# A change to a kernel

A Trainium2 kernel in raw Bass. Each change is traced through the code before it is run; then its result is given, and at the end why.

## The inputs

From the reference program:

~~~python
kernel_name = 'mk_early_fusion_d1_tok_img1024_r4_79979d'
~~~

The reference program's inputs, by name, type and shape:

~~~text
x: float32 [16, 3, 96, 96]
txt: float32 [16, 77, 256]
L0_tok_W: float32 [768, 256]
L0_tok_b: float32 [256]
L0_tok_cls_token: float32 [1, 1, 256]
L0_tok_pos_embedding: float32 [1, 37, 256]
L0_tok_gamma: float32 [256]
L0_tok_beta: float32 [256]
L0_attn_W_dq: float32 [128, 256]
L0_attn_W_uq: float32 [256, 128]
L0_attn_W_dkv: float32 [128, 256]
L0_attn_W_uk: float32 [256, 128]
L0_attn_W_uv: float32 [256, 128]
L0_attn_W_o: float32 [256, 256]
L0_ffn_w_gate: float32 [1024, 256]
L0_ffn_w_up: float32 [1024, 256]
L0_ffn_w_down: float32 [256, 1024]
~~~

## The kernel

This version passes the check below. Parts that the changes do not touch are left out, as marked.

~~~python
from contextlib import ExitStack
import concourse.bass as bass
from concourse import mybir
F32 = mybir.dt.float32
BF16 = mybir.dt.bfloat16
ALU = mybir.AluOpType
ACT = mybir.ActivationFunctionType
AX_X = mybir.AxisListType.X
P = 128
BATCH = 16
PAIRS = BATCH // 2
PATCH = 16
SIDE = 6
NPATCH = SIDE * SIDE
IMG = NPATCH + 1
TXT = 77
T = IMG + TXT
E = 256
EK = E // P
PK = 3 * PATCH * PATCH // P
B_AT = 64
ROWS = B_AT + IMG
HEADS = 16
HS = E // HEADS
LAT = 128
BANKS = 4
HPB = HEADS // BANKS
PARTS = 3
COPIES = 8
SHIFT = P - T
INNER = 1024
IK = INNER // P
HALF = INNER // 2
EPS = 1e-5
TINY = 1e-5
QMAX = 127.0
MAGIC = 1.5 * 2.0 ** 23
NEG = -1e30
def fusion_kernel(nc, patches, txt, tok_w, tok_b, cls, pos, gamma, beta, w_dq, w_uqT, w_dkv, w_uk,
                  w_uv, w_oT, w_gateT, w_upT, w_downT, identity, masks, out):
    with ExitStack() as ctx:
        def sb(name, shape, dt=F32):
            return ctx.enter_context(nc.sbuf_tensor(name, shape, dt))
        def psum(name, shape):
            return ctx.enter_context(nc.psum_tensor(name, shape, F32))
        def sem(name):
            return ctx.enter_context(nc.semaphore(name))
        ident = sb("ident", [P, P])
        ident_h = sb("ident_h", [P, P], BF16)
        picks = sb("picks", [P, BANKS + 1, P], BF16)
        mask_sb = sb("mask_sb", [P, 2, T], BF16)
        maxmask = sb("maxmask", [P, 2, HPB, T], BF16)
        w_emb = sb("w_emb", [P, PK, E])
        tokbias = sb("tokbias", [P, E])
        posrow = sb("posrow", [P, E])
# ... lines 56 to 58 left out
        uqT_sb = sb("uqT_sb", [P, E])
        dkv_sb = sb("dkv_sb", [P, E])
        uk_sb = sb("uk_sb", [P, EK, LAT])
        uv_sb = sb("uv_sb", [P, EK, LAT])
# ... lines 63 to 65 left out
        w_qkv = sb("w_qkv", [P, EK, 3 * E])
        wg_f = sb("wg_f", [P, EK * INNER])
        wu_f = sb("wu_f", [P, EK * INNER])
        wd_f = sb("wd_f", [P, IK * E])
        wg = sb("wg", [P, EK, INNER], BF16)
        wu = sb("wu", [P, EK, INNER], BF16)
        wd = sb("wd", [P, IK, E], BF16)
        ones = sb("ones", [P, P])
        eps_t = sb("eps_t", [P, 2])
        w_abs = sb("w_abs", [P, 4])
        w_mean = sb("w_mean", [P, 4])
        w_inv = sb("w_inv", [P, 4])
        w_fac = sb("w_fac", [P, 4])
        nhalf = sb("nhalf", [P, 2])
        h = sb("h", [P, BATCH, E])
        pat = sb("pat", [P, PK, ROWS])
        emb = sb("emb", [P, E])
        embn = sb("embn", [P, E])
        e_st = sb("e_st", [P, 6])
# ... lines 85 to 94 left out
        rest = sb("rest", [P, 2, 2 * E])
        stT = sb("stT", [P, 2, 2, 8 * T + SHIFT], BF16)
        vone = sb("vone", [P, 2, HEADS, HS + 1])
        nmax = sb("nmax", [P, HEADS])
        nmax_r = sb("nmax_r", [P, HEADS])
        nmax_p = sb("nmax_p", [P, HPB, BANKS, PARTS], BF16)
        prob = sb("prob", [P, BANKS, 4, T])
        rsum = sb("rsum", [P, HEADS])
        y = sb("y", [P, E])
# ... lines 104 to 114 left out
        ga = sb("ga", [P, 2, HALF])
        hid = sb("hid", [P, INNER])
        hq = sb("hq", [P, INNER])
        hqb = sb("hqb", [P, INNER], BF16)
        hT = sb("hT", [P, IK, T], BF16)
        res = sb("res", [P, 2, E])
        S_ps = psum("S_ps", [P, BANKS, 512])
        G_ps = psum("G_ps", [P, 512])
        U_ps = psum("U_ps", [P, 512])
        M0 = psum("M0", [P, 512])
        M1 = psum("M1", [P, 512])
        fT_ps = G_ps[:, :].bitcast(BF16)
        D_ps = U_ps[:, 0:E]
        emb_ps = M0[:, 0:E]
        St_ps = S_ps[:].rearrange("p j n -> p (j n)").bitcast(BF16).rearrange("p (j n) -> p j n", j=BANKS)
        M1_h = M1[:, :].bitcast(BF16)
        Y_ps = M0[:, 0:HEADS * (HS + 1)].rearrange("p (h d) -> p h d", h=HEADS)
        ld_const = sem("ld_const")
        ld_tok = sem("ld_tok")
        ld_row = sem("ld_row")
        ld_attn = sem("ld_attn")
        ld_ffn = sem("ld_ffn")
        ld_txt = sem("ld_txt")
        ld_pat = sem("ld_pat")
        stored = sem("stored")
        set_dve = sem("set_dve")
        set_pool = sem("set_pool")
        zero_rows = sem("zero_rows")
        wq_ps = sem("wq_ps")
        wq_sb = sem("wq_sb")
        keff_ps = sem("keff_ps")
        keff_sb = sem("keff_sb")
        wkv_ps = sem("wkv_ps")
        wkv_sb = sem("wkv_sb")
        wabs = sem("wabs")
        wsum = sem("wsum")
        wscale = sem("wscale")
        wstep = sem("wstep")
        wternary = sem("wternary")
        s_emb_ps = sem("s_emb_ps")
        s_emb = sem("s_emb")
        s_est = sem("s_est")
        s_emv = sem("s_emv")
        s_eve = sem("s_eve")
        s_ers = sem("s_ers")
        s_embn = sem("s_embn")
        s_embg = sem("s_embg")
# ... lines 162 to 201 left out
        s_ga = sem("s_ga")
        s_hid = sem("s_hid")
        s_hs = sem("s_hs")
        s_hq = sem("s_hq")
        s_hqb = sem("s_hqb")
        s_hT_ps = sem("s_hT_ps")
        s_hT = sem("s_hT")
        s_d_ps = sem("s_d_ps")
        s_res = sem("s_res")
        N_CONST, N_TOK, N_ROW, N_ATTN, N_FFN, N_TXT = 80, 16, 96, 96, 48, 48
        ZERO_ROWS = 2
        def hrow(i, x, a=0, b=T):
            return h[a:b, bass.ds(i * 2 + x, 1), :].rearrange("p o e -> p (o e)")
        block = ctx.enter_context(nc.Block())
        @block.sync
        def _(sp):
            sp.dma_start(pat[:], patches[0]).then_inc(ld_pat, 16)
            sp.dma_start(w_emb[:], tok_w.rearrange("(k p) e -> p k e", p=P)).then_inc(ld_tok, 16)
            sp.dma_start(ident[:], identity).then_inc(ld_const, 16)
            sp.dma_start(dq_sb[:], w_dq).then_inc(ld_attn, 16)
            sp.dma_start(uqT_sb[:], w_uqT).then_inc(ld_attn, 16)
            sp.dma_start(dkv_sb[:], w_dkv).then_inc(ld_attn, 16)
            sp.dma_start(uk_sb[:], w_uk.rearrange("(k p) e -> p k e", p=P)).then_inc(ld_attn, 16)
            sp.dma_start(uv_sb[:], w_uv.rearrange("(k p) e -> p k e", p=P)).then_inc(ld_attn, 16)
            sp.dma_start(oT_sb[:], w_oT.rearrange("(k p) e -> p k e", p=P)).then_inc(ld_attn, 16)
            sp.dma_start(wg_f[:].rearrange("p (k e) -> p k e", k=EK),
                         w_gateT.rearrange("(k p) e -> p k e", p=P)).then_inc(ld_ffn, 16)
            sp.dma_start(wu_f[:].rearrange("p (k e) -> p k e", k=EK),
                         w_upT.rearrange("(k p) e -> p k e", p=P)).then_inc(ld_ffn, 16)
            sp.dma_start(wd_f[:].rearrange("p (k e) -> p k e", k=IK),
                         w_downT.rearrange("(k p) e -> p k e", p=P)).then_inc(ld_ffn, 16)
            def load_patches(i):
                sp.wait_ge(s_emb_ps, i)
                sp.dma_start(pat[:], patches[bass.ds(i, 1)].rearrange("o p k r -> (o p) k r"))\
                    .then_inc(ld_pat, 16)
            def store(i):
                sp.wait_ge(s_res, i * 2 + 1)
                sp.dma_start(out[bass.ds(i * 2, 1)].rearrange("o t e -> (o t) e"), res[0:T, 0])\
                    .then_inc(stored, 16)
                sp.wait_ge(s_res, i * 2 + 2)
                o = out[bass.ds(i * 2 + 1, 1)].rearrange("o t e -> (o t) e")
                sp.dma_start(o[IMG:IMG + B_AT], res[0:B_AT, 1]).then_inc(stored, 16)
                sp.dma_start(o[0:IMG], res[B_AT:ROWS, 1]).then_inc(stored, 16)
                sp.dma_start(o[ROWS:T], res[ROWS:T, 1]).then_inc(stored, 16)
            load_patches(1)
            load_patches(2)
            with sp.Fori(1, PAIRS - 2) as i:
                load_patches(i + 2)
                store(i - 1)
            for i in range(PAIRS - 2, PAIRS + 1):
                store(i - 1)
            sp.wait_ge(stored, PAIRS * 64)
        @block.gpsimd
        def _(pool):
            pool.memset(tokbias[:], 0.0).then_inc(zero_rows, 1)
            pool.memset(posrow[:], 0.0).then_inc(zero_rows, 1)
            pool.memset(nhalf[:], -0.5).then_inc(set_pool, 1)
            pool.memset(ones[:], 1.0).then_inc(set_pool, 1)
            pool.memset(stT[:], 0.0).then_inc(set_pool, 1)
            pool.memset(vone[:], 1.0).then_inc(set_pool, 1)
            pool.memset(eps_t[:], EPS).then_inc(set_pool, 1)
            pool.wait_ge(set_pool, 5)
            def embed(i):
                pool.wait_ge(s_emv, i + 1)
                pool.tensor_tensor(e_ve[0:ROWS], e_mv[0:ROWS, 1:2], eps_t[0:ROWS, 0:1], ALU.add).then_inc(s_eve, 1)
                pool.wait_ge(s_eve, i + 1)
                pool.tensor_tensor(e_rs[0:ROWS], e_ve[0:ROWS], nhalf[0:ROWS, 0:1], ALU.pow).then_inc(s_ers, 1)
            def ln1(i):
                pool.wait_ge(s_amv, i * 2 + 2)
                pool.tensor_tensor(a_ve[0:T], a_mv[0:T, :, 1], eps_t[0:T], ALU.add).then_inc(s_ave, 1)
                pool.wait_ge(s_ave, i + 1)
                pool.tensor_tensor(a_rs[0:T], a_ve[0:T], nhalf[0:T], ALU.pow).then_inc(s_ars, 1)
            def part_c(i, x):
                n = i * 2 + x
                pool.wait_ge(s_partb, n * 2 + 2)
                r = rest[0:T, x].rearrange("p (s h o d) -> p s h o d", s=2, h=HEADS, o=1)
                pool.tensor_tensor(stk[0:T, x, 0, :, 6:8], r[:, 0].broadcast_to([T, HEADS, 2, HS]),
                                   stk[0:T, x, 0, :, 3:4].broadcast_to([T, HEADS, 2, HS]),
                                   ALU.subtract).then_inc(s_partc, 1)
                pool.tensor_tensor(stk[0:T, x, 1, :, 2:6:3], r[:, 1].broadcast_to([T, HEADS, 2, HS]),
                                   stk[0:T, x, 1, :, 1:2].broadcast_to([T, HEADS, 2, HS]),
                                   ALU.subtract).then_inc(s_partc, 1)
            def ln2(i, x):
                pool.wait_ge(s_fmv, i * 2 + x + 1)
                pool.tensor_tensor(f_ve[0:T], f_mv[0:T, 1:2], eps_t[0:T, 0:1], ALU.add).then_inc(s_fve, 1)
                pool.wait_ge(s_fve, i * 2 + x + 1)
                pool.tensor_tensor(f_rs[0:T], f_ve[0:T], nhalf[0:T, 0:1], ALU.pow).then_inc(s_frs, 1)
            def iteration(i, last=False):
                part_c(i, 0)
                part_c(i, 1)
                if i is not 0:
                    ln2(i - 1, 1)
                if not last:
                    embed(i + 1)
                    ln1(i + 1)
                ln2(i, 0)
            embed(0)
            ln1(0)
            iteration(0)
            with pool.Fori(1, PAIRS - 1) as i:
                iteration(i)
            iteration(PAIRS - 1, last=True)
            ln2(PAIRS - 1, 1)
        @block.scalar
        def _(act):
            act.dma_start(ident_h[:], masks[:, 0:P]).then_inc(ld_const, 16)
            act.dma_start(picks[:], masks[:, P:P * (BANKS + 2)].rearrange("p (m t) -> p m t", t=P)).then_inc(ld_const, 16)
            m = masks[:, P * (BANKS + 2):].rearrange("p (x m t) -> p x m t", x=2, t=T)
            act.dma_start(mask_sb[:], m[:, :, 0]).then_inc(ld_const, 16)
            act.dma_start(maxmask[:], m[:, :, 1:]).then_inc(ld_const, 16)
            act.wait_ge(zero_rows, ZERO_ROWS)
            for at in (0, B_AT):
                act.dma_start(tokbias[at:at + 1], cls[0]).then_inc(ld_row, 16)
                act.dma_start(tokbias[at + 1:at + IMG],
                              tok_b.rearrange("(o e) -> o e", o=1).broadcast_to([NPATCH, E])).then_inc(ld_row, 16)
                act.dma_start(posrow[at:at + IMG], pos[0]).then_inc(ld_row, 16)
            act.dma_start(gam[:], gamma.rearrange("(o e) -> o e", o=1).broadcast_to([P, E])).then_inc(ld_tok, 16)
            act.dma_start(bet[:], beta.rearrange("(o e) -> o e", o=1).broadcast_to([P, E])).then_inc(ld_tok, 16)
            hp = h[:].rearrange("p (i x) e -> p i x e", x=2)
            tp = txt.rearrange("(i x) t e -> t i x e", x=2)
            act.dma_start(hp[IMG:T, :, 0], tp[:, :, 0]).then_inc(ld_txt, 16)
            act.dma_start(hp[0:B_AT, :, 1], tp[0:B_AT, :, 1]).then_inc(ld_txt, 16)
            act.dma_start(hp[ROWS:T, :, 1], tp[B_AT:TXT, :, 1]).then_inc(ld_txt, 16)
            act.wait_ge(wq_ps, 1)
            act.activation(w_qkv[:, :, 0:E], G_ps[:].rearrange("p (k e) -> p k e", k=EK), ACT.Copy,
                           scale=HS ** -0.5).then_inc(wq_sb, 1)
            act.copy(wqT[:].rearrange("p k e -> p (k e)"), U_ps[:]).then_inc(wq_sb, 1)
            act.wait_ge(keff_ps, 1)
            act.copy(kv_eff[:], G_ps[:]).then_inc(keff_sb, 1)
            act.wait_ge(wkv_ps, 1)
            act.copy(w_qkv[:, 0, E:3 * E], U_ps[:]).then_inc(wkv_sb, 1)
            act.wait_ge(wkv_ps, 2)
            act.copy(w_qkv[:, 1, E:3 * E], G_ps[:]).then_inc(wkv_sb, 1)
            def evac_xnT(i):
                act.wait_ge(s_xnT_ps, i + 1)
                act.copy(xnT[:].rearrange("p k t -> p (k t)"), M0[:, 0:EK * 2 * T]).then_inc(s_xnT, 1)
            def part_a(i, x):
                act.wait_ge(s_qk_ps, i * 2 + x + 1)
                q = M1[0:T].rearrange("p (s h o d) -> p s h o d", s=2, h=HEADS, o=1)
                act.copy(stk[0:T, x, 0, :, 0:3], q[:, 0].broadcast_to([T, HEADS, 3, HS])).then_inc(s_parta, 1)
                act.copy(stk[0:T, x, 1, :, 0:7:3], q[:, 1].broadcast_to([T, HEADS, 3, HS])).then_inc(s_parta, 1)
            def part_b(i, x):
                act.wait_ge(s_rest, i * 2 + x + 1)
                r = rest[0:T, x].rearrange("p (s h o d) -> p s h o d", s=2, h=HEADS, o=1)
                act.copy(stk[0:T, x, 0, :, 3:6], r[:, 0].broadcast_to([T, HEADS, 3, HS])).then_inc(s_partb, 1)
                act.copy(stk[0:T, x, 1, :, 1:8:3], r[:, 1].broadcast_to([T, HEADS, 3, HS])).then_inc(s_partb, 1)
            def evac_stack(i, x):
                for n in range(4):
                    act.wait_ge(s_stk_ps, (i * 2 + x) * 4 + n + 1)
                    act.copy(stT[:, n % 2, n // 2, 0:8 * T], St_ps[:, n, 0:8 * T]).then_inc(s_stk, 1)
            def evac_max(i, x):
                act.wait_ge(s_nmT_ps, i * 2 + x + 1)
                act.copy(maxmask[0:BANKS * PARTS, x].rearrange("p c t -> p (c t)"),
                         M1_h[0:BANKS * PARTS, 0:HPB * T]).then_inc(s_nmT, 1)
            def evac_v(i):
                act.wait_ge(s_v_ps, i + 1)
                act.copy(vone[0:T, :, :, 0:HS],
                         M0[0:T].rearrange("p (x h d) -> p x h d", x=2, h=HEADS)).then_inc(s_v, 1)
            def exp(i, x):
                for n in range(2):
                    act.wait_ge(s_st_ps, (i * 2 + x) * 2 + n + 1)
                    if not (i is 0 and x == 0):
                        act.wait_ge(s_y_ps, i * 2 + x)
                    act.activation(prob[0:T, 2 * n:2 * n + 2].rearrange("p g c t -> p g (c t)"),
                                   S_ps[0:T, 2 * n:2 * n + 2, 0:4 * T], ACT.Exp).then_inc(s_prob, 1)
            def tanh(i, x, n):
                act.wait_ge(s_gu_ps, (i * 2 + x) * 2 + n + 1)
                act.activation(th[0:T, n], G_ps[0:T], ACT.Tanh, scale=xs[0:T, 2:3]).then_inc(s_th, 1)
            def evac_hT(i, x):
                act.wait_ge(s_hT_ps, i * 2 + x + 1)
                act.copy(hT[:].rearrange("p k t -> p (k t)"), fT_ps[:, 0:IK * T]).then_inc(s_hT, 1)
            def quant(i, x):
                act.wait_ge(s_hs, (i * 2 + x) * 5 + 4)
                act.activation(hq[0:T], hid[0:T], ACT.Copy, scale=hs[0:T, 4:5], bias=MAGIC).then_inc(s_hq, 1)
            def iteration(i, last=False):
                ffn = i is not 0
                part_b(i, 0)
                part_a(i, 1)
                if ffn:
                    tanh(i - 1, 0, 0)
                evac_v(i)
                part_b(i, 1)
                evac_stack(i, 0)
                if ffn:
                    tanh(i - 1, 0, 1)
                    quant(i - 1, 0)
                evac_max(i, 0)
                exp(i, 0)
                if ffn:
                    evac_hT(i - 1, 0)
                evac_stack(i, 1)
                if not last:
                    evac_xnT(i + 1)
                if ffn:
                    tanh(i - 1, 1, 0)
                    tanh(i - 1, 1, 1)
                evac_max(i, 1)
                exp(i, 1)
                if ffn:
                    quant(i - 1, 1)
                if not last:
                    part_a(i + 1, 0)
                if ffn:
                    evac_hT(i - 1, 1)
            evac_xnT(0)
            part_a(0, 0)
            iteration(0)
            with act.Fori(1, PAIRS - 1) as i:
                iteration(i)
            iteration(PAIRS - 1, last=True)
# ... lines 412 to 414 left out
                quant(PAIRS - 1, x)
                evac_hT(PAIRS - 1, x)
        @block.vector
        def _(dve):
            dve.wait_ge(ld_row, N_ROW)
            dve.tensor_tensor(tokbias[0:ROWS], tokbias[0:ROWS], posrow[0:ROWS], ALU.add).then_inc(set_dve, 1)
            def embed_stats(i):
                dve.wait_ge(s_emb_ps, i + 1)
                dve.tensor_tensor(emb[0:ROWS], emb_ps[0:ROWS], tokbias[0:ROWS], ALU.add).then_inc(s_emb, 1)
                dve.wait_ge(ld_txt, N_TXT)
                dve.wait_ge(s_emb, i + 1)
                dve.bn_stats(e_st[0:ROWS], emb[0:ROWS]).then_inc(s_est, 1)
                dve.wait_ge(ld_txt, N_TXT)
                dve.wait_ge(s_est, i + 1)
                dve.bn_aggr(e_mv[0:ROWS], e_st[0:ROWS]).then_inc(s_emv, 1)
            def embed_norm(i):
                dve.wait_ge(s_ers, i + 1)
                dve.tensor_scalar(embn[0:ROWS], emb[0:ROWS], e_mv[0:ROWS, 0:1], e_rs[0:ROWS, 0:1],
                                  ALU.subtract, ALU.mult).then_inc(s_embn, 1)
                dve.wait_ge(s_embn, i + 1)
                dve.tensor_tensor(emb[0:ROWS], embn[0:ROWS], gam[0:ROWS], ALU.mult).then_inc(s_embg, 1)
                dve.wait_ge(s_embg, i + 1)
                for x, at in ((0, 0), (1, B_AT)):
                    dve.tensor_tensor(hrow(i, x, at, at + IMG), emb[at:at + IMG], bet[at:at + IMG],
                                      ALU.add).then_inc(s_h[x], 1)
            def ln1_stats(i):
                for x in range(2):
                    dve.wait_ge(ld_txt, N_TXT)
                    dve.wait_ge(s_h[x], i + 1)
                    dve.bn_stats(a_st[0:T, x], hrow(i, x)).then_inc(s_ast[x], 1)
                for x in range(2):
                    dve.wait_ge(ld_txt, N_TXT)
                    dve.wait_ge(s_ast[x], i + 1)
                    dve.bn_aggr(a_mv[0:T, x], a_st[0:T, x]).then_inc(s_amv, 1)
            def ln1_norm(i):
                dve.wait_ge(s_ars, i + 1)
                if i is not 0:
                    dve.wait_ge(s_xnT_ps, i)
                for x in range(2):
                    dve.tensor_scalar(xn[0:T, x], hrow(i, x), a_mv[0:T, x, 0:1], a_rs[0:T, x:x + 1],
                                      ALU.subtract, ALU.mult).then_inc(s_xn, 1)
            def take_rest(i, x):
                n = i * 2 + x
                dve.wait_ge(s_parta, n * 2 + 2)
                dve.tensor_tensor(rest[0:T, x].rearrange("p (s h d) -> p s h d", s=2, h=HEADS),
                                  M1[0:T].rearrange("p (s h d) -> p s h d", s=2, h=HEADS),
                                  stk[0:T, x, :, :, 0], ALU.subtract).then_inc(s_rest, 1)
            def row_max(i, x):
                for j in range(BANKS):
                    dve.wait_ge(s_s_ps, (i * 2 + x) * 4 + j + 1)
                    dve.tensor_reduce(nmax[0:T, j * HPB:(j + 1) * HPB],
                                      S_ps[0:T, j, 0:HPB * T].rearrange("p (c k) -> p c k", c=HPB),
                                      AX_X, ALU.max, negate=True).then_inc(s_nmax, 1)
            def split_max(i, x):
                n = i * 2 + x
                dve.wait_ge(s_nmax, n * 4 + 4)
                whole = nmax[0:T].rearrange("p (j c) -> p j c", j=BANKS)
                left = nmax_r[0:T].rearrange("p (j c) -> p j c", j=BANKS)
                a, b, c = (nmax_p[0:T, :, :, k].rearrange("p c j -> p j c") for k in range(PARTS))
                dve.tensor_copy(a, whole).then_inc(s_nmp, 1)
                dve.wait_ge(s_nmp, n * 4 + 1)
                dve.tensor_tensor(left, whole, a, ALU.subtract).then_inc(s_nmp, 1)
                dve.wait_ge(s_nmp, n * 4 + 2)
                dve.tensor_copy(b, left).then_inc(s_nmp, 1)
                dve.wait_ge(s_nmp, n * 4 + 3)
                dve.tensor_tensor(c, left, b, ALU.subtract).then_inc(s_nmp, 1)
            def attn_out(i, x):
                dve.wait_ge(s_y_ps, i * 2 + x + 1)
                dve.reciprocal(rsum[0:T], Y_ps[0:T, :, HS]).then_inc(s_rsum, 1)
                dve.wait_ge(s_rsum, i * 2 + x + 1)
                dve.tensor_tensor(y[0:T].rearrange("p (h d) -> p h d", h=HEADS), Y_ps[0:T, :, 0:HS],
                                  rsum[0:T].rearrange("p (h o) -> p h o", o=1).broadcast_to([T, HEADS, HS]),
                                  ALU.mult).then_inc(s_y, 1)
                dve.wait_ge(s_y, i * 2 + x + 1)
                dve.tensor_tensor(hrow(i, x), hrow(i, x), y[0:T], ALU.add).then_inc(s_h2, 1)
            def ln2_stats(i, x):
                n = i * 2 + x
                dve.wait_ge(ld_txt, N_TXT)
                dve.wait_ge(s_h2, n + 1)
                dve.bn_stats(f_st[0:T], hrow(i, x)).then_inc(s_fst, 1)
                dve.wait_ge(ld_txt, N_TXT)
                dve.wait_ge(s_fst, n + 1)
                dve.bn_aggr(f_mv[0:T], f_st[0:T]).then_inc(s_fmv, 1)
            def ffn_in(i, x):
                n = i * 2 + x
                dve.wait_ge(s_frs, n + 1)
                dve.tensor_scalar(fx[0:T], hrow(i, x), f_mv[0:T, 0:1], f_rs[0:T, 0:1],
                                  ALU.subtract, ALU.mult).then_inc(s_fx, 1)
                dve.wait_ge(s_fx, n + 1)
                dve.tensor_reduce(xs[0:T, 0:1], fx[0:T], AX_X, ALU.max, apply_absolute_value=True).then_inc(s_xs, 1)
# ... lines 505 to 507 left out
                dve.reciprocal(xs[0:T, 4:5], xs[0:T, 1:2]).then_inc(s_xs, 1)
                dve.tensor_scalar(xs[0:T, 2:3], xs[0:T, 1:2], w_fac[0:T, 0:1], None, ALU.mult).then_inc(s_xs, 1)
                dve.tensor_scalar(xs[0:T, 3:4], xs[0:T, 1:2], xs[0:T, 1:2], w_fac[0:T, 1:2],
                                  ALU.mult, ALU.mult).then_inc(s_xs, 1)
                dve.wait_ge(s_xs, n * 6 + 3)
                dve.tensor_scalar(xs[0:T, 5:6], xs[0:T, 4:5], QMAX, None, ALU.mult).then_inc(s_xs, 1)
                dve.wait_ge(s_xs, n * 6 + 6)
                dve.tensor_scalar(fq[0:T], fx[0:T], xs[0:T, 5:6], MAGIC, ALU.mult, ALU.add).then_inc(s_fq, 1)
                dve.wait_ge(s_fq, n + 1)
                dve.tensor_scalar(fqb[0:T], fq[0:T], MAGIC, None, ALU.subtract).then_inc(s_fqb, 1)
            def evac_fxT(i, x):
                dve.wait_ge(s_fxT_ps, i * 2 + x + 1)
                dve.tensor_copy(fxT[:].rearrange("p k t -> p (k t)"), fT_ps[:, 0:EK * T]).then_inc(s_fxT, 1)
            def gate_up(i, x, n):
                c = (i * 2 + x) * 2 + n
                dve.wait_ge(s_th, c + 1)
                dve.scalar_tensor_tensor(ga[0:T, n], th[0:T, n], 1.0, G_ps[0:T], ALU.add, ALU.mult).then_inc(s_ga, 1)
                dve.wait_ge(s_ga, c + 1)
                dve.tensor_tensor(hid[0:T, n * HALF:(n + 1) * HALF], ga[0:T, n], U_ps[0:T],
                                  ALU.mult).then_inc(s_hid, 1)
            def hidden_scale(i, x):
                n = i * 2 + x
                dve.wait_ge(s_hid, n * 2 + 2)
                dve.tensor_reduce(hs[0:T, 0:1], hid[0:T], AX_X, ALU.max, apply_absolute_value=True).then_inc(s_hs, 1)
                dve.wait_ge(s_hs, n * 5 + 1)
                dve.tensor_scalar(hs[0:T, 1:2], hs[0:T, 0:1], xs[0:T, 3:4], TINY, ALU.mult, ALU.max).then_inc(s_hs, 1)
                dve.wait_ge(s_hs, n * 5 + 2)
                dve.reciprocal(hs[0:T, 2:3], hs[0:T, 1:2]).then_inc(s_hs, 1)
                dve.wait_ge(s_hs, n * 5 + 3)
                dve.tensor_scalar(hs[0:T, 4:5], hs[0:T, 2:3], xs[0:T, 3:4], QMAX, ALU.mult, ALU.mult).then_inc(s_hs, 1)
                dve.tensor_scalar(hs[0:T, 5:6], hs[0:T, 1:2], w_fac[0:T, 2:3], None, ALU.mult).then_inc(s_hs, 1)
            def hidden_int(i, x):
                n = i * 2 + x
                dve.wait_ge(s_hq, n + 1)
                dve.tensor_scalar(hqb[0:T], hq[0:T], MAGIC, None, ALU.subtract).then_inc(s_hqb, 1)
            def ffn_out(i, x):
                n = i * 2 + x
                dve.wait_ge(s_d_ps, n + 1)
                dve.wait_ge(s_hs, n * 5 + 5)
                if i is not 0:
                    dve.wait_ge(stored, i * 64)
                dve.scalar_tensor_tensor(res[0:T, x], D_ps[0:T], hs[0:T, 5:6], hrow(i, x),
                                         ALU.mult, ALU.add).then_inc(s_res, 1)
            dve.wait_ge(set_dve, 1)
            dve.wait_ge(ld_tok, 3 * 16)
            embed_stats(0)
            embed_norm(0)
            dve.wait_ge(ld_txt, N_TXT)
            ln1_stats(0)
            ln1_norm(0)
            take_rest(0, 0)
            def weight_scales():
                dve.wait_ge(ld_ffn, N_FFN)
                for n, w in enumerate((wg_f, wu_f, wd_f)):
                    dve.tensor_reduce(w_abs[:, n:n + 1], w[:], AX_X, ALU.add, apply_absolute_value=True).then_inc(wabs, 1)
                dve.wait_ge(wsum, 1)
                dve.tensor_scalar(w_mean[:, 0:3], U_ps[:, 0:3], 1.0 / (E * INNER), TINY, ALU.mult, ALU.max).then_inc(wscale, 1)
                dve.wait_ge(wscale, 1)
                dve.reciprocal(w_inv[:, 0:3], w_mean[:, 0:3]).then_inc(wscale, 1)
                dve.tensor_scalar(w_fac[:, 0:1], w_mean[:, 0:1], 0.5 / QMAX, None, ALU.mult).then_inc(wscale, 1)
                dve.tensor_scalar(w_fac[:, 1:2], w_mean[:, 0:1], w_mean[:, 1:2], 0.5 / QMAX / QMAX,
                                  ALU.mult, ALU.mult).then_inc(wscale, 1)
                dve.tensor_scalar(w_fac[:, 2:3], w_mean[:, 2:3], 1.0 / QMAX, None, ALU.mult).then_inc(wscale, 1)
            def ternary(n, w, wt):
                flat = wt[:].rearrange("p k e -> p (k e)")
                dve.wait_ge(wscale, 5)
                dve.tensor_scalar(w[:], w[:], w_inv[:, n:n + 1], MAGIC, ALU.mult, ALU.add).then_inc(wstep, 1)
                dve.wait_ge(wstep, 2 * n + 1)
                dve.tensor_scalar(flat, w[:], MAGIC, 1.0, ALU.subtract, ALU.min).then_inc(wstep, 1)
                dve.wait_ge(wstep, 2 * n + 2)
                dve.tensor_scalar(flat, flat, -1.0, None, ALU.max).then_inc(wternary, 1)
            def iteration(i, last=False):
                ffn = i is not 0
                if ffn:
                    evac_fxT(i - 1, 0)
                    attn_out(i - 1, 1)
                    ln2_stats(i - 1, 1)
                take_rest(i, 1)
                if ffn:
                    gate_up(i - 1, 0, 0)
                else:
                    weight_scales()
                row_max(i, 0)
                split_max(i, 0)
                if ffn:
                    gate_up(i - 1, 0, 1)
                    hidden_scale(i - 1, 0)
                    ffn_in(i - 1, 1)
                    hidden_int(i - 1, 0)
                if not last:
                    embed_stats(i + 1)
                if ffn:
                    evac_fxT(i - 1, 1)
                else:
                    ternary(0, wg_f, wg)
                if not last:
                    embed_norm(i + 1)
                    ln1_stats(i + 1)
                if ffn:
                    ffn_out(i - 1, 0)
                else:
                    ternary(1, wu_f, wu)
                if not last:
                    ln1_norm(i + 1)
                if ffn:
                    gate_up(i - 1, 1, 0)
                row_max(i, 1)
                split_max(i, 1)
                if ffn:
                    gate_up(i - 1, 1, 1)
                attn_out(i, 0)
                if ffn:
                    hidden_scale(i - 1, 1)
                ln2_stats(i, 0)
                if ffn:
                    hidden_int(i - 1, 1)
                else:
                    ternary(2, wd_f, wd)
                if not last:
                    take_rest(i + 1, 0)
                ffn_in(i, 0)
                if ffn:
                    ffn_out(i - 1, 1)
            iteration(0)
# ... lines 632 to 650 left out
        def _(pe):
            def transpose_xn(i):
                pe.wait_ge(s_xn, i * 2 + 2)
                pe.wait_ge(s_emb, i + 1)
                for x in range(2):
                    for k in range(EK):
                        mm = pe.transpose(M0[:, (k * 2 + x) * T:(k * 2 + x + 1) * T],
                                          xn[0:T, x, k * P:(k + 1) * P], ident[0:T, 0:T])
                mm.then_inc(s_xnT_ps, 1)
            def project_qk(i, x):
                if x == 0:
                    pe.wait_ge(s_xnT, i + 1)
                    if i is not 0:
                        pe.wait_ge(s_nmT, i * 2)
                else:
                    pe.wait_ge(s_rest, i * 2 + 1)
                for k in range(EK):
                    mm = pe.matmul(M1[0:T], xnT[:, k, x * T:(x + 1) * T], w_qkv[:, k, 0:2 * E],
                                   start=k == 0, stop=k == EK - 1)
                mm.then_inc(s_qk_ps, 1)
            def project_v(i):
                if i is not 0:
                    pe.wait_ge(s_y, i * 2)
                for x in range(2):
                    for k in range(EK):
                        mm = pe.matmul(M0[0:T, x * E:(x + 1) * E], xnT[:, k, x * T:(x + 1) * T],
                                       w_qkv[:, k, 2 * E:3 * E], start=k == 0, stop=k == EK - 1)
                mm.then_inc(s_v_ps, 1)
            def stack(i, x):
                n = i * 2 + x
                pe.wait_ge(s_partc, n * 2 + 2)
                for m in range(4):
                    if m % 2 == 0 and not (i is 0 and x == 0):
                        pe.wait_ge(s_prob, n * 2 - 1 + m // 2)
                    for hd in range(8):
                        mm = pe.transpose(St_ps[:, m, hd * T:(hd + 1) * T],
                                          stk[0:T, x, m % 2, m // 2 * 8 + hd].rearrange("p g d -> p (g d)"),
                                          ident_h[0:T, 0:T])
                    mm.then_inc(s_stk_ps, 1)
            def scores(i, x):
                for j in range(BANKS):
                    if j % 2 == 0:
                        pe.wait_ge(s_stk, (i * 2 + x) * 4 + j + 2)
                    pe.matmul(S_ps[:, j, 0:HPB * T], picks[:, BANKS],
                              mask_sb[:, x:x + 1].broadcast_to([P, HPB, T]), start=True, stop=False)
                    for c in range(HPB):
                        at = (j % 2 * HPB + c) * T
                        mm = pe.matmul(S_ps[:, j, c * T:(c + 1) * T], stT[:, 0, j // 2, at:at + P], stT[:, 1, j // 2, at:at + T],
                                       start=False, stop=c == HPB - 1)
                    mm.then_inc(s_s_ps, 1)
            def scores_T(i, x):
                for j in range(BANKS):
                    pe.wait_ge(s_nmax, (i * 2 + x) * 4 + j + 1)
                    for c in range(HPB):
                        at = (j % 2 * HPB + c) * T
                        pe.matmul(S_ps[:, j, c * T:(c + 1) * T], stT[:, 1, j // 2, at:at + P], stT[:, 0, j // 2, at:at + T],
                                  start=c == 0, stop=False)
            def transpose_max(i, x):
                pe.wait_ge(s_nmp, (i * 2 + x) * 4 + 4)
                for c in range(HPB):
                    mm = pe.transpose(M1_h[0:BANKS * PARTS, c * T:(c + 1) * T],
                                      nmax_p[0:T, c].rearrange("p j k -> p (j k)"), ident_h[0:T, 0:T])
                mm.then_inc(s_nmT_ps, 1)
            def add_max_mask(i, x):
                pe.wait_ge(s_nmT, i * 2 + x + 1)
                for j in range(BANKS):
                    mm = pe.matmul(S_ps[:, j, 0:HPB * T], picks[:, j],
                                   maxmask[:, x].rearrange("p c t -> p (c t)"), start=False, stop=True)
                    if j % 2:
                        mm.then_inc(s_st_ps, 1)
            def values(i, x, last=False):
                pe.wait_ge(s_prob, (i * 2 + x) * 2 + 2)
                pe.wait_ge(s_v, i + 1)
                if not last:
                    pe.wait_ge(s_xnT, i + 2)
                if x == 1:
                    pe.wait_ge(s_y, i * 2 + 1)
                for hd in range(HEADS):
                    mm = pe.matmul(Y_ps[0:T, hd], prob[0:T, hd // HPB, hd % HPB], vone[0:T, x, hd],
                                   start=True, stop=True)
                mm.then_inc(s_y_ps, 1)
            def embed(i, a=0, b=PK):
                if a == 0:
                    pe.wait_ge(ld_pat, (i + 1) * 16)
                    if i is not 0:
                        pe.wait_ge(s_v, i)
                for k in range(a, b):
                    mm = pe.matmul(emb_ps[0:ROWS], pat[:, k], w_emb[:, k], start=k == 0, stop=k == PK - 1)
                if b == PK:
                    mm.then_inc(s_emb_ps, 1)
            def transpose_fx(i, x):
                n = i * 2 + x
                pe.wait_ge(s_fqb, n + 1)
                if not (i is 0 and x == 0):
                    pe.wait_ge(s_hT, n)
                for k in range(EK):
                    mm = pe.transpose(fT_ps[:, k * T:(k + 1) * T], fqb[0:T, k * P:(k + 1) * P], ident_h[0:T, 0:T])
                mm.then_inc(s_fxT_ps, 1)
            def gate_up(i, x, n):
                c = (i * 2 + x) * 2 + n
                if n == 0:
                    pe.wait_ge(s_fxT, i * 2 + x + 1)
                    if not (i is 0 and x == 0):
                        pe.wait_ge(s_res, i * 2 + x)
                else:
                    pe.wait_ge(s_hid, c)
                for ps, w in ((G_ps, wg), (U_ps, wu)):
                    for k in range(EK):
                        mm = pe.matmul(ps[0:T], fxT[:, k], w[:, k, n * HALF:(n + 1) * HALF],
                                       start=k == 0, stop=k == EK - 1)
                mm.then_inc(s_gu_ps, 1)
            def transpose_hid(i, x):
                pe.wait_ge(s_hqb, i * 2 + x + 1)
                for k in range(IK):
                    mm = pe.transpose(fT_ps[:, k * T:(k + 1) * T], hqb[0:T, k * P:(k + 1) * P], ident_h[0:T, 0:T])
                mm.then_inc(s_hT_ps, 1)
            def down(i, x):
                pe.wait_ge(s_hT, i * 2 + x + 1)
                for k in range(IK):
                    mm = pe.matmul(D_ps[0:T], hT[:, k], wd[:, k], start=k == 0, stop=k == IK - 1)
                mm.then_inc(s_d_ps, 1)
            pe.wait_ge(ld_tok, 3 * 16)
            embed(0)
            pe.wait_ge(ld_const, N_CONST)
            pe.wait_ge(ld_attn, N_ATTN)
            for o in range(EK):
                pe.matmul(G_ps[:, o * E:(o + 1) * E], dq_sb[:, o * P:(o + 1) * P], uqT_sb[:], start=True, stop=True)
            for o in range(EK):
                mm = pe.matmul(U_ps[:, o * E:(o + 1) * E], uqT_sb[:, o * P:(o + 1) * P], dq_sb[:], start=True, stop=True)
            mm.then_inc(wq_ps, 1)
            pe.wait_ge(wq_sb, 2)
# ... lines 782 to 786 left out
            pe.wait_ge(keff_sb, 1)
            for k, ps in enumerate((U_ps, G_ps)):
                pe.matmul(ps[:], dkv_sb[:, k * P:(k + 1) * P], kv_eff[:], start=True, stop=True).then_inc(wkv_ps, 1)
            pe.wait_ge(set_pool, 5)
            transpose_xn(0)
            pe.wait_ge(wkv_sb, 2)
            project_qk(0, 0)
            def iteration(i, last=False):
                ffn = i is not 0
                project_qk(i, 1)
                if ffn:
                    gate_up(i - 1, 0, 0)
                project_v(i)
                stack(i, 0)
                if ffn:
                    gate_up(i - 1, 0, 1)
                else:
                    pe.wait_ge(wabs, 3)
                    pe.matmul(U_ps[:, 0:3], ones[:], w_abs[:, 0:3], start=True, stop=True).then_inc(wsum, 1)
                scores(i, 0)
                if not last:
                    embed(i + 1, 0, 2)
                scores_T(i, 0)
                pe.wait_ge(s_rest, i * 2 + 2)
                transpose_max(i, 0)
                if not last:
                    embed(i + 1, 2, 4)
                add_max_mask(i, 0)
                if ffn:
                    transpose_hid(i - 1, 0)
                if not last:
                    embed(i + 1, 4, PK)
                if ffn:
                    down(i - 1, 0)
                    transpose_fx(i - 1, 1)
                stack(i, 1)
                if ffn:
                    gate_up(i - 1, 1, 0)
                if not last:
                    transpose_xn(i + 1)
                scores(i, 1)
                if ffn:
                    gate_up(i - 1, 1, 1)
                values(i, 0, last)
                scores_T(i, 1)
                transpose_max(i, 1)
                add_max_mask(i, 1)
                if not last:
                    project_qk(i + 1, 0)
                if ffn:
                    transpose_hid(i - 1, 1)
                values(i, 1, last)
                if ffn:
                    down(i - 1, 1)
                transpose_fx(i, 0)
# ... lines 842 to 853 left out
def kernel(x, txt, L0_tok_W, L0_tok_b, L0_tok_cls_token, L0_tok_pos_embedding, L0_tok_gamma, L0_tok_beta,
# ... lines 855 to 867 left out
    masks = np.zeros((P, P * (BANKS + 2) + 2 * (1 + HPB) * T), ml_dtypes.bfloat16)
# ... lines 869 to 873 left out
    for n, o in enumerate((order, order_b)):
# ... lines 875 to 877 left out
        masks[SHIFT:P, at + T:at + (1 + HPB) * T] = np.tile(m.T, (1, HPB))
# ... lines 879 to 887 left out
    args = {k: nc.dram_tensor(k, v.shape, mybir.dt.from_np(v.dtype), kind="ExternalInput").ap()
            for k, v in arrays.items()}
    out = nc.dram_tensor("out", (BATCH, T, E), F32, kind="ExternalOutput").ap()
# ... lines 891 to 894 left out
~~~

## The check

Each version is built for the chip and then run in the instruction-level simulator with its race detector on. The run must end, and the outputs must be finite and agree with the reference within bounds. A version can fail by a data race, a semaphore race, a deadlock, NaN or inf, wrong values, a read of memory that it has not written, or a refusal by the build. The simulator fills memory that was never written with NaN and refuses most reads of bytes that still belong to an earlier tile.

## Change 1, to the kernel above

~~~diff
--- before.py
+++ after.py
@@ -72,6 +72,7 @@
         wd = sb("wd", [P, IK, E], BF16)
         ones = sb("ones", [P, P])
         eps_t = sb("eps_t", [P, 2])
+        scratch = sb("scratch", [P, EK * INNER], BF16)
         w_abs = sb("w_abs", [P, 4])
         w_mean = sb("w_mean", [P, 4])
         w_inv = sb("w_inv", [P, 4])
@@ -130,10 +131,12 @@
         M1_h = M1[:, :].bitcast(BF16)
         Y_ps = M0[:, 0:HEADS * (HS + 1)].rearrange("p (h d) -> p h d", h=HEADS)
         ld_const = sem("ld_const")
+        ld_emb = sem("ld_emb")
         ld_tok = sem("ld_tok")
         ld_row = sem("ld_row")
         ld_attn = sem("ld_attn")
         ld_ffn = sem("ld_ffn")
+        ld_txt_first = sem("ld_txt_first")
         ld_txt = sem("ld_txt")
         ld_pat = sem("ld_pat")
         stored = sem("stored")
@@ -149,6 +152,7 @@
         wabs = sem("wabs")
         wsum = sem("wsum")
         wscale = sem("wscale")
+        wround = sem("wround")
         wstep = sem("wstep")
         wternary = sem("wternary")
         s_emb_ps = sem("s_emb_ps")
@@ -208,7 +212,7 @@
         s_hT = sem("s_hT")
         s_d_ps = sem("s_d_ps")
         s_res = sem("s_res")
-        N_CONST, N_TOK, N_ROW, N_ATTN, N_FFN, N_TXT = 80, 16, 96, 96, 48, 48
+        N_CONST, N_EMB, N_TOK, N_ROW, N_ATTN, N_FFN, N_TXT = 80, 16, 32, 96, 96, 48, 48
         ZERO_ROWS = 2
         def hrow(i, x, a=0, b=T):
             return h[a:b, bass.ds(i * 2 + x, 1), :].rearrange("p o e -> p (o e)")
@@ -216,14 +220,13 @@
         @block.sync
         def _(sp):
             sp.dma_start(pat[:], patches[0]).then_inc(ld_pat, 16)
-            sp.dma_start(w_emb[:], tok_w.rearrange("(k p) e -> p k e", p=P)).then_inc(ld_tok, 16)
-            sp.dma_start(ident[:], identity).then_inc(ld_const, 16)
+            sp.dma_start(w_emb[:], tok_w.rearrange("(k p) e -> p k e", p=P)).then_inc(ld_emb, 16)
             sp.dma_start(dq_sb[:], w_dq).then_inc(ld_attn, 16)
             sp.dma_start(uqT_sb[:], w_uqT).then_inc(ld_attn, 16)
-            sp.dma_start(dkv_sb[:], w_dkv).then_inc(ld_attn, 16)
             sp.dma_start(uk_sb[:], w_uk.rearrange("(k p) e -> p k e", p=P)).then_inc(ld_attn, 16)
             sp.dma_start(uv_sb[:], w_uv.rearrange("(k p) e -> p k e", p=P)).then_inc(ld_attn, 16)
             sp.dma_start(oT_sb[:], w_oT.rearrange("(k p) e -> p k e", p=P)).then_inc(ld_attn, 16)
+            sp.dma_start(dkv_sb[:], w_dkv).then_inc(ld_attn, 16)
             sp.dma_start(wg_f[:].rearrange("p (k e) -> p k e", k=EK),
                          w_gateT.rearrange("(k p) e -> p k e", p=P)).then_inc(ld_ffn, 16)
             sp.dma_start(wu_f[:].rearrange("p (k e) -> p k e", k=EK),
@@ -257,7 +260,7 @@
             pool.memset(posrow[:], 0.0).then_inc(zero_rows, 1)
             pool.memset(nhalf[:], -0.5).then_inc(set_pool, 1)
             pool.memset(ones[:], 1.0).then_inc(set_pool, 1)
-            pool.memset(stT[:], 0.0).then_inc(set_pool, 1)
+            pool.memset(stT[:, :, :, 8 * T:], 0.0).then_inc(set_pool, 1)
             pool.memset(vone[:], 1.0).then_inc(set_pool, 1)
             pool.memset(eps_t[:], EPS).then_inc(set_pool, 1)
             pool.wait_ge(set_pool, 5)
@@ -304,11 +307,14 @@
             ln2(PAIRS - 1, 1)
         @block.scalar
         def _(act):
+            act.dma_start(ident[:], identity).then_inc(ld_const, 16)
             act.dma_start(ident_h[:], masks[:, 0:P]).then_inc(ld_const, 16)
-            act.dma_start(picks[:], masks[:, P:P * (BANKS + 2)].rearrange("p (m t) -> p m t", t=P)).then_inc(ld_const, 16)
-            m = masks[:, P * (BANKS + 2):].rearrange("p (x m t) -> p x m t", x=2, t=T)
-            act.dma_start(mask_sb[:], m[:, :, 0]).then_inc(ld_const, 16)
-            act.dma_start(maxmask[:], m[:, :, 1:]).then_inc(ld_const, 16)
+            hp = h[:].rearrange("p (i x) e -> p i x e", x=2)
+            tp = txt.rearrange("(i x) t e -> t i x e", x=2)
+            def load_text(a, b, loaded):
+                act.dma_start(hp[IMG:T, a:b, 0], tp[:, a:b, 0]).then_inc(loaded, 16)
+                act.dma_start(hp[0:B_AT, a:b, 1], tp[0:B_AT, a:b, 1]).then_inc(loaded, 16)
+                act.dma_start(hp[ROWS:T, a:b, 1], tp[B_AT:TXT, a:b, 1]).then_inc(loaded, 16)
             act.wait_ge(zero_rows, ZERO_ROWS)
             for at in (0, B_AT):
                 act.dma_start(tokbias[at:at + 1], cls[0]).then_inc(ld_row, 16)
@@ -317,11 +323,12 @@
                 act.dma_start(posrow[at:at + IMG], pos[0]).then_inc(ld_row, 16)
             act.dma_start(gam[:], gamma.rearrange("(o e) -> o e", o=1).broadcast_to([P, E])).then_inc(ld_tok, 16)
             act.dma_start(bet[:], beta.rearrange("(o e) -> o e", o=1).broadcast_to([P, E])).then_inc(ld_tok, 16)
-            hp = h[:].rearrange("p (i x) e -> p i x e", x=2)
-            tp = txt.rearrange("(i x) t e -> t i x e", x=2)
-            act.dma_start(hp[IMG:T, :, 0], tp[:, :, 0]).then_inc(ld_txt, 16)
-            act.dma_start(hp[0:B_AT, :, 1], tp[0:B_AT, :, 1]).then_inc(ld_txt, 16)
-            act.dma_start(hp[ROWS:T, :, 1], tp[B_AT:TXT, :, 1]).then_inc(ld_txt, 16)
+            load_text(0, 1, ld_txt_first)
+            act.dma_start(picks[:], masks[:, P:P * (BANKS + 2)].rearrange("p (m t) -> p m t", t=P)).then_inc(ld_const, 16)
+            m = masks[:, P * (BANKS + 2):].rearrange("p (x m t) -> p x m t", x=2, t=T)
+            act.dma_start(mask_sb[:], m[:, :, 0]).then_inc(ld_const, 16)
+            act.dma_start(maxmask[:], m[:, :, 1:]).then_inc(ld_const, 16)
+            load_text(1, PAIRS, ld_txt)
             act.wait_ge(wq_ps, 1)
             act.activation(w_qkv[:, :, 0:E], G_ps[:].rearrange("p (k e) -> p k e", k=EK), ACT.Copy,
                            scale=HS ** -0.5).then_inc(wq_sb, 1)
@@ -373,6 +380,12 @@
             def quant(i, x):
                 act.wait_ge(s_hs, (i * 2 + x) * 5 + 4)
                 act.activation(hq[0:T], hid[0:T], ACT.Copy, scale=hs[0:T, 4:5], bias=MAGIC).then_inc(s_hq, 1)
+            def sum_abs(n, w):
+                act.wait_ge(ld_ffn, N_FFN)
+                act.activation(scratch[:], w[:], ACT.Abs, accum_out=w_abs[:, n:n + 1]).then_inc(wabs, 1)
+            def round_weights(n, w):
+                act.wait_ge(wscale, 5)
+                act.activation(w[:], w[:], ACT.Copy, scale=w_inv[:, n:n + 1], bias=MAGIC).then_inc(wround, 1)
             def iteration(i, last=False):
                 ffn = i is not 0
                 part_b(i, 0)
@@ -385,20 +398,28 @@
                 if ffn:
                     tanh(i - 1, 0, 1)
                     quant(i - 1, 0)
+                else:
+                    sum_abs(0, wg_f)
                 evac_max(i, 0)
                 exp(i, 0)
                 if ffn:
                     evac_hT(i - 1, 0)
+                else:
+                    round_weights(0, wg_f)
                 evac_stack(i, 1)
                 if not last:
                     evac_xnT(i + 1)
                 if ffn:
                     tanh(i - 1, 1, 0)
                     tanh(i - 1, 1, 1)
+                else:
+                    round_weights(1, wu_f)
                 evac_max(i, 1)
                 exp(i, 1)
                 if ffn:
                     quant(i - 1, 1)
+                else:
+                    round_weights(2, wd_f)
                 if not last:
                     part_a(i + 1, 0)
                 if ffn:
@@ -421,10 +442,10 @@
             def embed_stats(i):
                 dve.wait_ge(s_emb_ps, i + 1)
                 dve.tensor_tensor(emb[0:ROWS], emb_ps[0:ROWS], tokbias[0:ROWS], ALU.add).then_inc(s_emb, 1)
-                dve.wait_ge(ld_txt, N_TXT)
+                dve.wait_ge(ld_row, N_ROW)
                 dve.wait_ge(s_emb, i + 1)
                 dve.bn_stats(e_st[0:ROWS], emb[0:ROWS]).then_inc(s_est, 1)
-                dve.wait_ge(ld_txt, N_TXT)
+                dve.wait_ge(ld_row, N_ROW)
                 dve.wait_ge(s_est, i + 1)
                 dve.bn_aggr(e_mv[0:ROWS], e_st[0:ROWS]).then_inc(s_emv, 1)
             def embed_norm(i):
@@ -438,12 +459,13 @@
                     dve.tensor_tensor(hrow(i, x, at, at + IMG), emb[at:at + IMG], bet[at:at + IMG],
                                       ALU.add).then_inc(s_h[x], 1)
             def ln1_stats(i):
+                texts = ld_txt_first if i is 0 else ld_txt
                 for x in range(2):
-                    dve.wait_ge(ld_txt, N_TXT)
+                    dve.wait_ge(texts, N_TXT)
                     dve.wait_ge(s_h[x], i + 1)
                     dve.bn_stats(a_st[0:T, x], hrow(i, x)).then_inc(s_ast[x], 1)
                 for x in range(2):
-                    dve.wait_ge(ld_txt, N_TXT)
+                    dve.wait_ge(texts, N_TXT)
                     dve.wait_ge(s_ast[x], i + 1)
                     dve.bn_aggr(a_mv[0:T, x], a_st[0:T, x]).then_inc(s_amv, 1)
             def ln1_norm(i):
@@ -549,16 +571,15 @@
                 dve.scalar_tensor_tensor(res[0:T, x], D_ps[0:T], hs[0:T, 5:6], hrow(i, x),
                                          ALU.mult, ALU.add).then_inc(s_res, 1)
             dve.wait_ge(set_dve, 1)
-            dve.wait_ge(ld_tok, 3 * 16)
+            dve.wait_ge(ld_tok, N_TOK)
             embed_stats(0)
             embed_norm(0)
-            dve.wait_ge(ld_txt, N_TXT)
             ln1_stats(0)
             ln1_norm(0)
             take_rest(0, 0)
             def weight_scales():
                 dve.wait_ge(ld_ffn, N_FFN)
-                for n, w in enumerate((wg_f, wu_f, wd_f)):
+                for n, w in ((1, wu_f), (2, wd_f)):
                     dve.tensor_reduce(w_abs[:, n:n + 1], w[:], AX_X, ALU.add, apply_absolute_value=True).then_inc(wabs, 1)
                 dve.wait_ge(wsum, 1)
                 dve.tensor_scalar(w_mean[:, 0:3], U_ps[:, 0:3], 1.0 / (E * INNER), TINY, ALU.mult, ALU.max).then_inc(wscale, 1)
@@ -570,11 +591,9 @@
                 dve.tensor_scalar(w_fac[:, 2:3], w_mean[:, 2:3], 1.0 / QMAX, None, ALU.mult).then_inc(wscale, 1)
             def ternary(n, w, wt):
                 flat = wt[:].rearrange("p k e -> p (k e)")
-                dve.wait_ge(wscale, 5)
-                dve.tensor_scalar(w[:], w[:], w_inv[:, n:n + 1], MAGIC, ALU.mult, ALU.add).then_inc(wstep, 1)
-                dve.wait_ge(wstep, 2 * n + 1)
+                dve.wait_ge(wround, n + 1)
                 dve.tensor_scalar(flat, w[:], MAGIC, 1.0, ALU.subtract, ALU.min).then_inc(wstep, 1)
-                dve.wait_ge(wstep, 2 * n + 2)
+                dve.wait_ge(wstep, n + 1)
                 dve.tensor_scalar(flat, flat, -1.0, None, ALU.max).then_inc(wternary, 1)
             def iteration(i, last=False):
                 ffn = i is not 0
@@ -769,7 +788,7 @@
                 for k in range(IK):
                     mm = pe.matmul(D_ps[0:T], hT[:, k], wd[:, k], start=k == 0, stop=k == IK - 1)
                 mm.then_inc(s_d_ps, 1)
-            pe.wait_ge(ld_tok, 3 * 16)
+            pe.wait_ge(ld_emb, N_EMB)
             embed(0)
             pe.wait_ge(ld_const, N_CONST)
             pe.wait_ge(ld_attn, N_ATTN)
~~~

### Trace

1. The hunks in order.
- SBUF: new `scratch` [P, 2048] BF16, 4096 bytes per partition.
- Semaphores: new `ld_emb`, `ld_txt_first`, `wround`. Constants: `N_EMB` = 16, `N_TOK` 16 to 32.
- Sync queue: `w_emb` moves to `ld_emb`, `ident` leaves, `dkv_sb` moves last among the attention loads.
- Pool: the `stT` memset shrinks to columns `8 * T:`.
- Scalar DMAs: `ident` enters. Text is split into pair 0 (`ld_txt_first`) and pairs 1 to 7 (`ld_txt`). The masks move between the two.
- Scalar compute: new `sum_abs(0, wg_f)` and three `round_weights`, placed in `iteration`'s not-ffn branches.
- Vector: `embed_stats` waits on `ld_row`, `ln1_stats` picks its text semaphore, `ld_tok` is awaited at `N_TOK`, one `ld_txt` wait goes, `weight_scales` reduces only `wu_f` and `wd_f`, and `ternary` waits on `wround` in place of its multiply.
- Tensor: the first wait becomes `ld_emb` 16.

2. DMA counts. `ld_const` receives `ident`, `ident_h`, `picks`, `mask_sb`, `maxmask`: 5 x 16 = 80 = `N_CONST`. `ld_attn` receives six loads, 96, and is awaited whole, so moving `dkv_sb` is harmless. `ld_tok` now holds `gam` and `bet`, 32. `embed(0)` on the tensor engine reads `pat` and `w_emb` only; `ld_pat` 16 and `ld_emb` 16 cover them. `ident` is first read by `transpose_xn(0)`, which sits after `pe.wait_ge(ld_const, N_CONST)`.

3. Is any `stT` byte now read unwritten? Each row has 912 + 14 = 926 columns. `evac_stack` writes 0:912 on all 128 partitions, and the memset writes 912:926. The last read starts at 7 * 114 = 798 and ends at 926. The columns 912:926 are guarded by `pe.wait_ge(set_pool, 5)`, and the rest by `s_stk`, awaited at 2 and 4 for pair 0. Five `set_pool` increments remain. This closes.

4. Can text for pair 0 be read before it lands? Three DMAs on `ld_txt_first` give 48. `ln1_stats(0)` has the Python integer 0, so it waits there before `bn_stats`. `ln1_stats(1)` and the dynamic trips wait for `ld_txt` 48, which is pairs 1 to 7. The removed `ld_txt` wait in `embed_stats(0)` lets `embed_norm(0)` write `h` while text lands. Image rows are 0:37 for x = 0 and 64:101 for x = 1, and text rows are 37:114, then 0:64 and 101:114. The bytes are disjoint. `attn_out(0, ·)` reads these rows later on the same vector stream, after the first-text wait.

5. Weight sums. The scalar engine writes `w_abs[:, 0:1]` and the vector engine columns 1 and 2. `wabs` gets exactly 1 + 2 = 3 increments and is awaited only at 3, so no subset can meet the wait. `sum_abs` waits for `ld_ffn` 48. Its accumulator target is F32, and the Trainium skill (ScalarE activation tables) says the accumulator adds the fp32 results, so a BF16 `scratch` does not coarsen the sum.

6. Is `round_weights` safe in memory? It waits `wscale` 5, the full count: 1 for `w_mean`, 1 for `w_inv`, 3 for `w_fac`. `wscale` follows `wsum`, which follows `wabs` 3, so every read of the raw weights has ended. Scale pointer plus immediate bias under Copy is the form `quant` uses. `ternary` reads after `wround` n + 1, and the increments come in order 0, 1, 2 from one engine. No race appears here. `wstep` counts 1, 2, 3 against waits of n + 1, which agree.

7. Does the first new wait chain make progress? Scalar, i = 0: `part_b(0,0)`, `part_a(0,1)`, `evac_v(0)`, `part_b(0,1)`, `evac_stack(0,0)`, `sum_abs(0)`. The tensor engine issues all of `stack(0, 0)` before `pe.wait_ge(wabs, 3)`, so `evac_stack(0, 0)` finishes and `sum_abs` runs. The vector engine passes its two reductions, `wsum` arrives, and `wscale` reaches 5. `scores(0, 0)`, `row_max(0, 0)` and `split_max(0, 0)` proceed, then `evac_max(0, 0)` and `exp(0, 0)`. `round_weights(0, wg_f)` raises `wround` to 1. Vector `ternary(0)` waits for exactly 1 and passes.

8. Now the second one. After `ternary(0)` the vector stream runs `embed_norm(1)`, `ln1_stats(1)`, then `ternary(1, wu_f, wu)`, and only after it `if not last: ln1_norm(i + 1)`. `ternary(1)` begins with `dve.wait_ge(wround, n + 1)`, which is `wround` >= 2.

9. Who raises `wround` to 2? Scalar `round_weights(1, wu_f)`. Its predecessors after `round_weights(0)` are `evac_stack(0, 1)` and `evac_xnT(1)`, because the order is `if not last: evac_xnT(i + 1)` and then the `if ffn` / `else`. `evac_stack(0, 1)` can complete: `stack(0, 1)` needs `s_partc` 4 and `s_prob` 1 and 2, all available.

10. `evac_xnT(1)` executes `act.wait_ge(s_xnT_ps, i + 1)` with i = 1, so it needs 2. `transpose_xn(0)` gave 1. The second increment is from `transpose_xn(1)` on the tensor engine, which first executes `pe.wait_ge(s_xn, i * 2 + 2)` = 4. `ln1_norm(0)` gave 2, and the other two come from `ln1_norm(1)`, which stands behind `ternary(1)` on the vector stream.

11. The cycle: vector `ternary(1)` waits for scalar `round_weights(1)`; that is behind `evac_xnT(1)`; that waits for tensor `transpose_xn(1)`; that waits for vector `ln1_norm(1)`, behind `ternary(1)`. Each link is a wait or program order on one stream. Could another producer break it? `s_xn` is raised only in `ln1_norm`, `s_xnT_ps` only in `transpose_xn`, and `wround` only in `round_weights`. In the code before the change `ternary(1)` waited only for `wscale` 5 and vector-local steps, so the link to the scalar stream is new.

12. Remaining place: `round_weights(2)` comes after `exp(0, 1)` and is awaited by `ternary(2)`, which follows `attn_out(0, 0)`. `split_max(0, 1)` is earlier on the vector stream, so that pair alone would not form a loop. It is never reached. Space: the total cannot be formed exactly, and growth is 4 KiB.

13. Weighing: memory ordering, counts and operands closed. The cycle of step 11 depends on no timing and occurs in the first iteration, before any output is stored. The forecast is a hang with the scalar, vector and tensor streams blocked on `s_xnT_ps` 2, `wround` 2 and `s_xn` 4.

Verdict before the run: it deadlocks (chance of passing: 2 in 100).

### Result

The version deadlocked.

~~~text
DeadlockException: Deadlock detected!
simulate(): machine quiescent with 12 timeline(s) still parked — deadlock:
  Core 0: ACT waits for PE, PE waits for DVE, DVE waits for ACT.
  The program has branches, so an instruction said to be still to come may never run.
  Core 0: ACT is stuck at I-314 (TensorCopy, kernel.py:344): s_xnT_ps (Sem141) is 1 and must be >= 2. PE I-1419 (Matmult, kernel.py:676) would add 1, but comes 4 instructions after I-1415, where PE is stuck; 1 more instruction would add to it.
  Core 0: PE is stuck at I-1415 (EventSemaphore, just before kernel.py:676): s_xn (Sem140) is 2 and must be >= 4. DVE I-653 (TensorScalarPtr, kernel.py:476) would add 1, but comes 3 instructions after I-648, where DVE is stuck; 3 more instructions would add to it.
  Core 0: DVE is stuck at I-648 (TensorScalarPtr, kernel.py:595): wround (Sem122) is 1 and must be >= 2. ACT I-3
~~~

## Trying a fix

Step 11 found this cycle: ACT holds s_xnT_ps 1 of 2, PE s_xn 2 of 4, and DVE wround 1 of 2, where the message is cut. With `ternary(1)` left ahead of `ln1_norm(1)` on the vector stream, the second wround increment must precede evac_xnT(1); placing round_weights(1, wu_f) after round_weights(0, wg_f) supplies it and keeps rounding on ACT.

~~~diff
--- before.py
+++ after.py
@@ -407,4 +407,5 @@
                 else:
                     round_weights(0, wg_f)
+                    round_weights(1, wu_f)
                 evac_stack(i, 1)
                 if not last:
@@ -413,6 +414,4 @@
                     tanh(i - 1, 1, 0)
                     tanh(i - 1, 1, 1)
-                else:
-                    round_weights(1, wu_f)
                 evac_max(i, 1)
                 exp(i, 1)
~~~

Both roundings need only wscale 5, already reached, so ternary(1) and ln1_norm(1) can pass before evac_xnT(1) waits. The wround order stays 0, 1, 2, and no space is added. round_weights(2) needs exp(0, 1), whose vector producers precede ternary(2), so no second loop shows. The remaining risk is a value difference from rounding on the scalar engine or a fault in left-out lines; it is modest. Chance of passing: 88 in 100.

The patched version passed the check.

The run confirms that the patch cures the deadlock; the patched version was not run on a chip. It keeps the rounding on the scalar engine. It gives up `evac_stack(0, 1)` running ahead of `round_weights(1, wu_f)`. More order than needed is small: by step 9 `evac_stack(0, 1)` can complete, so the call could also stand between it and `evac_xnT(i + 1)`.

## Why change 1 failed

The rule comes from the code: a stream's wait blocks all that follows it, so the increment it needs must not stand behind anything that the blocked part has still to supply. Before the change the multiply by `w_inv` ran on the vector engine itself, after `wscale` 5, so `ternary(1, wu_f, wu)` needed nothing at or behind `evac_xnT(1)` on the scalar stream. A chip would hang too (not run): the Trainium skill's page on debugging hangs lists unsatisfiable semaphore waits as a cause.

The trace in hindsight. The forecast was right. Steps 8 to 11 decided it, and the message confirms them.

Step 3 gives only part of one count: "`s_stk`, awaited at 2 and 4 for pair 0". By `(i * 2 + x) * 4 + j + 2`, pair 0 waits at 2 and 4 for x = 0 and also at 6 and 8 for x = 1. Its conclusion stands.

The trace named no second fault, and none showed. The patched version keeps the split text loads, the smaller `stT` memset, the `scratch` sum and `round_weights`, so its pass in the simulator settles the doubts of steps 2 to 6 and 12 for the checker.

To carry over. When work moves from one engine to another and leaves a wait behind, list what precedes the new producer on its stream and follow each of those waits back; if one needs something issued after the new wait on the consumer's stream, the kernel hangs.
